# Graph-attention layer: query/key projection on four PSUM banks, with the early row-maximum score pieces started during the projection and thinned out over the value projection

A Trainium2 kernel in raw Bass, reviewed for correctness before it was run.

## The reference

~~~python
import numpy as np
import jax
import jax.numpy as jnp
def _softmax(x, axis=-1):
    return jax.nn.softmax(x, axis=axis)
def _gelu(x):
    return jax.nn.gelu(x, approximate=True)
def _silu(x):
    return jax.nn.silu(x)
def _sigmoid(x):
    return jax.nn.sigmoid(x)
def _layernorm(x, axis=-1, eps=1e-05):
    m = jnp.mean(x, axis=axis, keepdims=True)
    v = jnp.var(x, axis=axis, keepdims=True)
    return (x - m) / jnp.sqrt(v + eps)
def _scatter_add(tgt, idx, src, axis=0):
    return tgt.at[idx].add(src)
def _segment_sum(src, seg, n):
    return jax.ops.segment_sum(src, seg, n)
kernel_name = 'mk_adj_ffn_d2_adj_r2_6200ca'
def setup_inputs(seed: int=0):
    np.random.seed(seed)
    _w = jnp.asarray
    def _rec_inputs():
        import jax
        import jax.numpy as jnp
        _gk = jax.random.key(seed)
        x = -0.0002928 + 1 * jax.random.normal(jax.random.fold_in(_gk, 1), (2048, 256), jnp.float32)
        _a = jax.random.bernoulli(jax.random.fold_in(_gk, 2), 0.000976562, (2048, 2048))
        _a = jnp.logical_or(_a, jnp.swapaxes(_a, -1, -2))
        _a = jnp.logical_or(_a, jnp.eye(2048, dtype=bool))
        _af = _a.astype(jnp.float32)
        adj = _af
        return (x, adj)
    x, adj = _rec_inputs()
    def _L0_gnn_setup():
        import jax, jax.numpy as jnp
        import numpy as np
        N = 4096
        D_IN = 256
        D_OUT = 256
        NEG_BIG = -9000000000000000.0
        key = jax.random.key(seed)
        kx, ka, kw, kb, kn, ke = jax.random.split(key, 6)
        x = jax.random.normal(kx, (N, D_IN), dtype=jnp.float32)
        adj = (jax.random.uniform(ka, (N, N)) > 0.9).astype(jnp.float32)
        stdv = 1.0 / np.sqrt(D_OUT)
        weight = jax.random.uniform(kw, (D_IN, D_OUT), minval=-stdv, maxval=stdv, dtype=jnp.float32)
        bias = jax.random.uniform(kb, (D_OUT,), minval=-stdv, maxval=stdv, dtype=jnp.float32)
        node_w = jax.random.uniform(kn, (D_IN, 1), minval=-1.0, maxval=1.0, dtype=jnp.float32)
        stdv_e = 1.0 / np.sqrt(D_IN)
        edge_w = jax.random.uniform(ke, (D_IN, D_IN), minval=-stdv_e, maxval=stdv_e, dtype=jnp.float32)
        return {'x': x, 'adj': adj, 'weight': weight, 'bias': bias, 'node_w': node_w, 'edge_w': edge_w}
    _L0_gnn_all = _L0_gnn_setup()
    _L0_gnn_in = {k: v for k, v in _L0_gnn_all.items() if k in ('weight', 'bias', 'node_w', 'edge_w')}
    del _L0_gnn_all
    def _L0_ffn_setup():
        import jax, jax.numpy as jnp
        import numpy as np
        B, T, H = (8, 4096, 256)
        E, R = (4, 16)
        SCALE = 0.04
        key = jax.random.key(seed)
        ks = jax.random.split(key, 7)
        return {'x': jax.random.normal(ks[0], (B, T, H), jnp.float32), 'gate_w': jax.random.normal(ks[1], (E, H), jnp.float32) * SCALE, 'thr_w': jax.random.normal(ks[2], (1, H), jnp.float32) * SCALE, 'fc1_w': jax.random.normal(ks[3], (E, H, H), jnp.float32) * SCALE, 'lora_A': jax.random.normal(ks[4], (E, H, R), jnp.float32) * SCALE, 'lora_B': jax.random.normal(ks[5], (E, R, H), jnp.float32) * SCALE, 'fc2_w': jax.random.normal(ks[6], (E, H, H), jnp.float32) * SCALE}
    _L0_ffn_all = _L0_ffn_setup()
    _L0_ffn_in = {k: v for k, v in _L0_ffn_all.items() if k in ('gate_w', 'thr_w', 'fc1_w', 'lora_A', 'lora_B', 'fc2_w')}
    del _L0_ffn_all
    def _L1_gnn_setup():
        import jax, jax.numpy as jnp
        import numpy as np
        N = 2048
        INPUT_DIM = 256
        KEY_DIM = 64
        OUT_DIM = 256
        N_HEADS = 8
        IDENTITY_BIAS = 0.01
        MASK_VAL = 1e+16
        def _xavier(key, shape, gain=np.sqrt(2.0)):
            std = gain * np.sqrt(2.0 / (shape[-2] + shape[-1]))
            return jax.random.normal(key, shape, dtype=jnp.float32) * np.float32(std)
        key = jax.random.key(seed)
        kx, ka, kk, kq, kv, ko = jax.random.split(key, 6)
        node_matrix = jax.random.normal(kx, (N, INPUT_DIM), dtype=jnp.float32)
        adjacency_matrix = jax.random.bernoulli(ka, 0.01, (N, N)).astype(jnp.float32)
        Wks = _xavier(kk, (N_HEADS, INPUT_DIM, KEY_DIM))
        Wqs = _xavier(kq, (N_HEADS, INPUT_DIM, KEY_DIM))
        Wvs = _xavier(kv, (N_HEADS, INPUT_DIM, KEY_DIM))
        Wo = _xavier(ko, (N_HEADS, KEY_DIM, OUT_DIM))
        return {'node_matrix': node_matrix, 'adjacency_matrix': adjacency_matrix, 'Wks': Wks, 'Wqs': Wqs, 'Wvs': Wvs, 'Wo': Wo}
    _L1_gnn_all = _L1_gnn_setup()
    _L1_gnn_in = {k: v for k, v in _L1_gnn_all.items() if k in ('Wks', 'Wqs', 'Wvs', 'Wo')}
    del _L1_gnn_all
    def _L1_ffn_setup():
        import jax, jax.numpy as jnp
        import numpy as np
        B, S, D_IN, D_OUT, K = (4, 2048, 256, 256, 8)
        key = jax.random.key(seed)
        k1, k2, k3, k4 = jax.random.split(key, 4)
        scale_w = 1.0 / np.sqrt(D_IN)
        return {'x': jax.random.normal(k1, (B, S, D_IN), dtype=jnp.float32), 'expert_weights': jax.random.normal(k2, (K, D_OUT, D_IN), dtype=jnp.float32) * scale_w, 'expert_biases': jax.random.normal(k3, (K, D_OUT), dtype=jnp.float32) * 0.02, 'mixer_w': jax.random.normal(k4, (K, D_IN), dtype=jnp.float32) * scale_w, 'mixer_b': jnp.zeros((K,), dtype=jnp.float32)}
    _L1_ffn_all = _L1_ffn_setup()
    _L1_ffn_in = {k: v for k, v in _L1_ffn_all.items() if k in ('expert_weights', 'expert_biases', 'mixer_w', 'mixer_b')}
    del _L1_ffn_all
    return {'x': x, 'adj': adj, 'L0_gnn_weight': _L0_gnn_in['weight'], 'L0_gnn_bias': _L0_gnn_in['bias'], 'L0_gnn_node_w': _L0_gnn_in['node_w'], 'L0_gnn_edge_w': _L0_gnn_in['edge_w'], 'L0_ffn_gate_w': _L0_ffn_in['gate_w'], 'L0_ffn_thr_w': _L0_ffn_in['thr_w'], 'L0_ffn_fc1_w': _L0_ffn_in['fc1_w'], 'L0_ffn_lora_A': _L0_ffn_in['lora_A'], 'L0_ffn_lora_B': _L0_ffn_in['lora_B'], 'L0_ffn_fc2_w': _L0_ffn_in['fc2_w'], 'L1_gnn_Wks': _L1_gnn_in['Wks'], 'L1_gnn_Wqs': _L1_gnn_in['Wqs'], 'L1_gnn_Wvs': _L1_gnn_in['Wvs'], 'L1_gnn_Wo': _L1_gnn_in['Wo'], 'L1_ffn_expert_weights': _L1_ffn_in['expert_weights'], 'L1_ffn_expert_biases': _L1_ffn_in['expert_biases'], 'L1_ffn_mixer_w': _L1_ffn_in['mixer_w'], 'L1_ffn_mixer_b': _L1_ffn_in['mixer_b']}
def reference(x, adj, L0_gnn_weight, L0_gnn_bias, L0_gnn_node_w, L0_gnn_edge_w, L0_ffn_gate_w, L0_ffn_thr_w, L0_ffn_fc1_w, L0_ffn_lora_A, L0_ffn_lora_B, L0_ffn_fc2_w, L1_gnn_Wks, L1_gnn_Wqs, L1_gnn_Wvs, L1_gnn_Wo, L1_ffn_expert_weights, L1_ffn_expert_biases, L1_ffn_mixer_w, L1_ffn_mixer_b):
    import jax
    import jax.numpy as jnp
    def _L0_gnn_ref(x, adj, weight, bias, node_w, edge_w):
        import jax, jax.numpy as jnp
        import numpy as np
        N = 4096
        D_IN = 256
        D_OUT = 256
        NEG_BIG = -9000000000000000.0
        node_att = jax.nn.softmax(x @ node_w, axis=0)
        h = x @ edge_w
        e = h @ h.T
        e = jnp.where(adj > 0, e, NEG_BIG)
        edge_att = jax.nn.softmax(e, axis=1)
        combined_att = node_att * edge_att
        support = x @ weight
        output = adj * combined_att @ support
        return output + bias
    def _L0_ffn_ref(x, gate_w, thr_w, fc1_w, lora_A, lora_B, fc2_w):
        import jax, jax.numpy as jnp
        import numpy as np
        B, T, H = (8, 4096, 256)
        E, R = (4, 16)
        SCALE = 0.04
        b, t, h = x.shape
        e = gate_w.shape[0]
        xf = x.reshape(-1, h)
        gate_logits = jax.nn.softmax(xf @ gate_w.T, axis=-1)
        thresholds = jax.nn.sigmoid(xf @ thr_w.T) * (1.0 / e)
        adapted = gate_logits - thresholds
        selected = (adapted >= 0).astype(xf.dtype)
        weights = adapted * selected
        wsum = jnp.sum(weights, axis=-1, keepdims=True)
        wsum = jnp.where(wsum == 0, jnp.ones_like(wsum), wsum)
        weights = weights / wsum
        hidden = jax.nn.relu(jnp.einsum('ni,ehi->neh', xf, fc1_w))
        lo = jnp.einsum('neh,ehr->ner', hidden, lora_A)
        lo = jnp.einsum('ner,ero->neo', lo, lora_B)
        expert_out = jnp.einsum('neo,edo->ned', lo, fc2_w)
        out = jnp.einsum('ne,ned->nd', weights, expert_out)
        return out.reshape(b, t, h)
    def _L1_gnn_ref(node_matrix, adjacency_matrix, Wks, Wqs, Wvs, Wo):
        import jax, jax.numpy as jnp
        import numpy as np
        N = 2048
        INPUT_DIM = 256
        KEY_DIM = 64
        OUT_DIM = 256
        N_HEADS = 8
        IDENTITY_BIAS = 0.01
        MASK_VAL = 1e+16
        def _xavier(key, shape, gain=np.sqrt(2.0)):
            std = gain * np.sqrt(2.0 / (shape[-2] + shape[-1]))
            return jax.random.normal(key, shape, dtype=jnp.float32) * np.float32(std)
        n = node_matrix.shape[0]
        kd = Wks.shape[-1]
        eye = jnp.eye(n, dtype=node_matrix.dtype)
        adj = jnp.maximum(adjacency_matrix, eye)
        q = jnp.einsum('nd,hdk->hnk', node_matrix, Wqs)
        k = jnp.einsum('nd,hdk->hnk', node_matrix, Wks)
        v = jnp.einsum('nd,hdk->hnk', node_matrix, Wvs)
        scores = jnp.einsum('hqk,hmk->hqm', q, k) * kd ** (-0.5)
        scores = scores + IDENTITY_BIAS * eye - MASK_VAL * (1.0 - adj)
        att = jax.nn.softmax(scores, axis=-1)
        return jnp.einsum('hqm,hmk,hko->qo', att, v, Wo)
    def _L1_ffn_ref(x, expert_weights, expert_biases, mixer_w, mixer_b):
        import jax, jax.numpy as jnp
        import numpy as np
        B, S, D_IN, D_OUT, K = (4, 2048, 256, 256, 8)
        logits = jnp.einsum('bsi,ki->bsk', x, mixer_w) + mixer_b
        coeffs = jax.nn.softmax(logits, axis=-1)
        expert_out = jnp.einsum('bsi,koi->bsko', x, expert_weights)
        y = jnp.einsum('bsk,bsko->bso', coeffs, expert_out)
        y = y + jnp.einsum('bsk,ko->bso', coeffs, expert_biases)
        return y
    x = x + _L0_gnn_ref(_layernorm(x, axis=-1), adj, L0_gnn_weight, L0_gnn_bias, L0_gnn_node_w, L0_gnn_edge_w)
    x = x + _L0_ffn_ref(_layernorm(x, axis=-1)[None], L0_ffn_gate_w, L0_ffn_thr_w, L0_ffn_fc1_w, L0_ffn_lora_A, L0_ffn_lora_B, L0_ffn_fc2_w)[0]
    x = x + _L1_gnn_ref(_layernorm(x, axis=-1), adj, L1_gnn_Wks, L1_gnn_Wqs, L1_gnn_Wvs, L1_gnn_Wo)
    x = x + _L1_ffn_ref(_layernorm(x, axis=-1)[None], L1_ffn_expert_weights, L1_ffn_expert_biases, L1_ffn_mixer_w, L1_ffn_mixer_b)[0]
    return x
_drawn_inputs = setup_inputs
def setup_inputs(seed=0):
    import zlib
    import numpy as np
    out = dict(_drawn_inputs(seed))
    spreads = {'L1_ffn_mixer_b': (0.0, 0.8)}
    factors = {'L0_gnn_weight': 4.903,
     'L0_gnn_node_w': 3.407,
     'L0_ffn_thr_w': 8.0,
     'L1_ffn_expert_biases': 8.0}
    for name, (base, spread) in spreads.items():
        noise = np.random.default_rng([zlib.crc32(name.encode()), seed]).standard_normal(out[name].shape)
        drawn = base * np.exp(spread * noise) if base else spread * noise
        out[name] = jnp.asarray(drawn.astype(out[name].dtype))
    for name, factor in factors.items():
        out[name] = (out[name] * factor).astype(out[name].dtype)
    return out
~~~

## The kernel before

This version passed the check below.

Parts that the change does not touch are left out, as marked.

~~~python
from contextlib import ExitStack, contextmanager
import numpy as np
import concourse.bass as bass
from concourse import mybir
F32 = mybir.dt.float32
F16 = mybir.dt.float16
BF16 = mybir.dt.bfloat16
ALU = mybir.AluOpType
ACT = mybir.ActivationFunctionType
AX = mybir.AxisListType
RMAX = bass.bass_isa.ReduceOp.max
RADD = bass.bass_isa.ReduceOp.add
P = 128
STAGES = 4
class Tally:
    def __init__(self, eng, sem):
        self.eng, self.sem, self.n = eng, sem, 0
    def add(self, ins):
        ins.then_inc(self.sem, 1)
        self.n = self.n + 1
        return ins
    def wait(self):
# ... lines 23 to 35 left out
def gnn_moe_program(nc, x, adj, w_gnn0, g_bias, w_ffn0, lora_a, lora_bt, fc2, w_gnn1, wo, w_ffn1, expert_biases, mixer_b, out):
    N, D = x.shape
    NT = N // P
    HT = NT // 2
    QT = NT // 4
    KD = D // P
    C = 512
    NCH = N // C
    TPC = C // P
    E, _, R = lora_a.shape
    ER = E * R
    HD = 64
    H = wo.shape[0] // HD
    KC = H * HD // P
    NE = expert_biases.shape[0]
    EPS = 1e-5
    WS = 64.0
    MASKED = -1e16
    SCALE = float(HD) ** -0.5
    EYE_A, EYE_B = product_pair(0.01 / SCALE)
    with ExitStack() as ctx:
        def sem(name):
            return ctx.enter_context(nc.semaphore(name))
        def sems(name, n):
            return [sem(f"{name}{i}") for i in range(n)]
        def sb(name, shape, dt=F32):
            return ctx.enter_context(nc.sbuf_tensor(name, shape, dt))
        X = sb("X", [P, NT, D])
        MASK = sb("MASK", [P, NT, N], BF16)
# ... lines 65 to 71 left out
        XT = [(xt_low[:, 0], xt_low[:, 1])] * 3 + [(xt_area(81)[:, 0], xt_area(81)[:, 1])]
# ... lines 73 to 76 left out
        W = [weights(104, 109, KD, D + D + 1), weights(104, 112.25, KD, E * D + E + 1), weights(83, 49, KD, 3 * H * HD),
             weights(8, 81, KC, D), weights(16, 33, KD, NE * D + NE)]
        W_OF = (0, 1, 2, 4)
        PIECES = 3
        SPLITS = (1, 2, 3, 4, 4 + PIECES)
# ... lines 82 to 84 left out
        PROJECTED = ((0, 3), (3, 5), (5, 7), (7, 8))
# ... lines 86 to 89 left out
        PROB = [area(48 + 8 * s, N) for s in range(2)]
        PTh, PTl = ([area(64 + 8 * s + 4 * part, N // 2, F16) for s in range(2)] for part in range(2))
        ADJ = [area(80 + 8 * s, N) for s in range(2)]
        MROW = [area(96 + 4 * s, N // 2, BF16) for s in range(2)]
        HID = area(16, E * KD * C).rearrange("p (o n) -> p o n", o=E * KD)
        FC2 = area(66, E * KD * D).rearrange("p (o n) -> p o n", o=E * KD)
        BT = area(74, E * KD * ER).rearrange("p (o n) -> p o n", o=E * KD)
        LA = area(76, E * KD * ER).rearrange("p (o n) -> p o n", o=E * KD)
        MM = area(78, D)
        LOWT = area(79, C)
        GX = area(32, NT * P).rearrange("p (t n) -> p t n", t=NT)
        GT = area(40, N)
        VW = 2 * HD + 1
        V = area(16.25, NT * H * VW // 2, F16).rearrange("p (t h d) -> p t h d", t=NT, h=H)
        QKS = [[area(97 + 8 * s + 4 * q, N // 2, F16) for q in range(2)] for s in range(2)]
        ATT = area(49, NT * H * HD).rearrange("p (t n) -> p t n", t=NT)
        KS, QD, QL, KO = ([area(81 + 16 * s + 4 * q, N // 2, F16) for s in range(2)] for q in range(4))
        PF = [area(113 + 2 * s, C) for s in range(4)]
        PH = [area(s, C // 2, F16) for s in range(4)]
        PL = [area(4 + s, C // 2, F16) for s in range(4)]
        MJUNK = [area(12 + b, C // 2, BF16) for b in range(2)]
        MJUNK0 = [area(66 + b, C // 2, BF16) for b in range(2)]
        ATh, ATl = ([area(2 * part + s, C // 2, F16) for s in range(2)] for part in range(2))
        BIAS_ROWS = (0, 32, 64)
        BSTAGE = area(101, D)
        BB = area(97, D // 2, F16)
        GX1 = area(50, NT * P).rearrange("p (t n) -> p t n", t=NT)
        GT1 = area(58, N // 2, F16)
        XN = [area(62 + 2 * s, 2 * D).rearrange("p (t d) -> p t d", t=2) for s in range(2)]
# ... lines 119 to 125 left out
        STATS = sb("STATS", [P, NT, 6])
        small = sb("small", [P, 7, NT])
        MEAN, VAR, RSTD, SD, TA, TB, NMR = (small[:, i, :] for i in range(7))
        ZC = sb("ZC", [P, NT])
        NATT = sb("NATT", [P, NT])
        zs = sb("zs", [P, 8])
        MX = sb("MX", [P, 2, NCH])
        NMX = sb("NMX", [P, 2])
        RSUM = sb("RSUM", [P, 2])
        RSC = sb("RSC", [P, 4])
        LG = sb("LG", [P, NT, 8])
        GW = sb("GW", [P, NT, 8])
        GS = sb("GS", [P, 4, NT])
        MQ = sb("MQ", [P, TPC, NCH])
        MQ0 = sb("MQ0", [P, TPC * (NCH - 1), NCH])
        MR = sb("MR", [P, TPC])
        MNEG = sb("MNEG", [P, 2, TPC])
        RD = sb("RD", [P, TPC])
        OC = area(14, TPC * VW).rearrange("p (q d) -> p q d", q=TPC)
        idle_cells = sb("idle_cells", [P, NT])
        ST_BANKS, O_BANKS, MAX_BANKS = (0, 1, 4, 7), (2, 3), (5, 6)
        QK = nc.dram_tensor("qk_scratch", [2, 2, H, HD, N], F16).ap()
        PS = [ctx.enter_context(nc.psum_tensor(f"PS{b}", [P, C], F32)) for b in range(8)]
# ... lines 149 to 172 left out
        qk_psum, qk_high, qk_low, qk_stored = sem("qk_psum"), sem("qk_high"), sems("qk_low", 2), sems("qk_stored", 2)
        stack_in, row_ones = sems("stack_in", 2), sem("row_ones")
        rmax_psum, rmax_read = sems("rmax_psum", 2), sems("rmax_read", 2)
        rmax_ready, rneg_ready, rrow_psum, rrow_ready = (sem(n) for n in ("rmax_ready", "rneg_ready", "rrow_psum", "rrow_ready"))
        st_ready, exp_done, pv_done = sems("st_ready", 4), sems("exp_done", 4), sems("pv_done", 4)
        pl_ready, att_ready = sems("pl_ready", 4), sem("att_ready")
        v_high = sems("v_high", 2)
        rden_ready, att_read, halves_added = sem("rden_ready"), sems("att_read", 2), sem("halves_added")
        at_psum, ath_ready, atl_ready = sems("at_psum", 2), sems("ath_ready", 2), sems("atl_ready", 2)
        wo_psum, wo_read = sems("wo_psum", 2), sems("wo_read", 2)
        gtl_ready = sem("gtl_ready")
        y_psum, y_read = sem("y_psum"), sems("y_read", 4)
        bias_psum, bias_read = sem("bias_psum"), sem("bias_read")
        stored = sem("stored")
        start_at_one = [*mask_ready, *xn_transposed, *xl_ready, *hl_ready, *z_copied, *e_read, *ptl_ready, *o_read, *o_ready,
                        *mask_stored, *nmax_ready, *hid_ready, *f0_read, *qk_low, *qk_stored, *v_read, *rmax_read, *exp_done,
                        *att_read, att_ready, *pv_done, *at_psum, *ath_ready, *atl_ready, *wo_read, *wo_psum, *y_read, low_ready, bias_read]
        block = ctx.enter_context(nc.Block())
        x_tiles = x.rearrange("(t p) d -> p t d", p=P)
        out_tiles = out.rearrange("(t p) d -> p t d", p=P)
        adj_tiles = adj.rearrange("(t p) n -> t p n", p=P)
        LAST_CHUNK, FIRST_CHUNKS = range(NCH - 1, NCH), range(NCH - 1)
        LAG = 3
        SHIFT = 7
        ROW_AT = SHIFT + 2
        def maxima_piece(ic, j):
            if j < SHIFT:
                return 3, ic > 0, (ic - 1) % NCH, NT - SHIFT + j
            return 4, True, ic, j - SHIFT
        @block.sync
        def _(sp):
            def load_weights(layer, w):
                sp.dma_start(W[layer][0], w.rearrange("(k p) n -> p k n", p=P)).then_inc(w_in, 16)
            for half in range(2):
                tiles = slice(half * HT, (half + 1) * HT)
                sp.dma_start(X[:, tiles, :], x_tiles[:, tiles, :]).then_inc(x_in[half], 16)
            load_weights(0, w_gnn0)
            sp.dma_start(gbias[:, :], g_bias.rearrange("(a d) -> a d", a=1).to_broadcast([P, D])).then_inc(small_in, 16)
            sp.dma_start(mbias[:, :], mixer_b.rearrange("(a d) -> a d", a=1).to_broadcast([P, NE])).then_inc(small_in, 16)
            def adjacency(it):
                for s in range(2):
                    sp.wait_ge(mask_ready[s], it + 1)
                    sp.dma_start(ADJ[s], adj_tiles[2 * it + s, :, :]).then_inc(adj_in[s], 16)
                for s in range(2):
                    sp.wait_ge(mask_ready[s], it + 2)
                    sp.dma_start(MASK[:, 2 * it + s, :], MROW[s]).then_inc(mask_stored[s], 16)
            adjacency(0)
            sp.wait_ge(z_max, 1)
# ... lines 221 to 241 left out
            if cut(2):
                return
            def store_pair(pair):
                for q in range(2):
                    sp.wait_ge(qk_low[q], NCH * pair + NCH + 1)
                    for part in range(2):
                        sp.dma_start(QK[q, part, bass.ds(2 * pair, 2), :, :].rearrange("h d n -> (h d) n"),
                                     QKS[q][part]).then_inc(qk_stored[q], 16)
            def load_stack(h, s):
                for tile, at, q, part in ((KS, 0, 1, 0), (KS, HD, 1, 1), (QD, 0, 0, 0), (QD, HD, 0, 0),
                                          (QL, 0, 0, 1), (KO, 0, 1, 0)):
                    sp.dma_start(tile[s][at:at + HD, :], QK[q, part, h, :, :]).then_inc(stack_in[s], 16)
            store_pair(0)
            for q in range(2):
# ... lines 256 to 262 left out
            with sp.Fori(1, H // 2) as pair:
                for s in range(2):
                    sp.wait_ge(st_ready[3], 32 * pair + 16 * s - 16)
                    load_stack(2 * pair + s, s)
            load_weights(3, wo)
# ... lines 268 to 273 left out
            for row in BIAS_ROWS:
                sp.dma_start(BSTAGE[row:row + NE, :], expert_biases).then_inc(small_in, 16)
            with sp.Fori(0, NT) as t:
                sp.wait_ge(bias_read, t + 2)
# ... lines 278 to 280 left out
        def _(pool):
# ... lines 282 to 288 left out
            for s in range(2):
                pool.wait_ge(xn_transposed[s], QT + 1)
            nc.gpsimd.tensor_tensor(X[:, :, :], X[:, :, :], gbias[:, :].unsqueeze(1).to_broadcast([P, NT, D]),
                                    ALU.add).then_inc(bias_added, 1)
# ... lines 293 to 353 left out
        def _(pe):
# ... lines 355 to 393 left out
            with pe.Fori(0, QT) as it:
                for r in range(4):
                    s = r % 2
                    pe.wait_ge(z_copied[s], 2 * it + 1)
                    split_product(PS[4 + r][:, 0:D + 1], lambda a, k: xt[a][:, k, bass.ds((4 * it + r) * P, P)],
                                  lambda b, k: w[b][:, k, D:2 * D + 1]).then_inc(sup_psum[s], 1)
            def edge_scores(t, chunks):
                for c in chunks:
                    pe.wait_ge(e_read[c], t + 1)
                    split_product(PS[c][:, :], lambda a, k: (HTh, HTl)[a][:, k, bass.ds(t * P, P)],
                                  lambda b, k: (HTh, HTl)[b][:, k, c * C:(c + 1) * C]).then_inc(e_ready[c], 1)
            def edge_output(it, s, next_tile):
                t = 2 * it + s
# ... lines 407 to 448 left out
            def narrow_products(bank, first, cols):
                def pair_of_tiles(n):
                    for t in (2 * n, 2 * n + 1):
                        split_product(PS[bank][:, t * cols:(t + 1) * cols], lambda a, k: xt[a][:, k, t * P:(t + 1) * P],
                                      lambda b, k: w[b][:, k, first:first + cols]).then_inc(lg_ready, 1)
                return pair_of_tiles
            transpose_nodes(1, narrow_products(2, E * D, E + 1))
# ... lines 456 to 460 left out
            LOW_LAG = 2
            def hidden(c, o):
                b = o % 4
                pe.wait_ge(hid_ready[b], 2 * c + o // 4 + 1)
                split_product(PS[4 + b][:, :], lambda a, k: w[a][:, k, o * P:(o + 1) * P],
                              lambda bb, k: xt[bb][:, k, bass.ds(c * C, C)]).then_inc(hid_psum[b], 1)
            def adapter(c, o):
                pe.wait_ge(hid_ready[o % 4], 2 * c + o // 4 + 2)
# ... lines 469 to 481 left out
            def gates_transposed():
                pe.wait_ge(gx_ready, 1)
                for g in range(NCH):
# ... lines 485 to 488 left out
                    last.then_inc(gt_psum[g % 2], 1)
            def expert_chunk(c, before):
                for o in range(E * KD):
                    hidden(c, o)
                    if o >= LOW_LAG:
                        adapter(c, o - LOW_LAG)
                    elif before is not None:
                        adapter(before, E * KD + o - LOW_LAG)
                    if o == 4 and before is not None:
                        expert_outputs(before)
            expert_chunk(0, None)
            gates_transposed()
            pe.wait_ge(gt_ready, NCH)
            with pe.Fori(1, NCH) as c:
                expert_chunk(c, c - 1)
            for o in range(E * KD - LOW_LAG, E * KD):
                adapter(NCH - 1, o)
            expert_outputs(NCH - 1)
            if STAGES < 3:
                return
            pe.wait_ge(x_ready, 2)
            transpose_nodes(2)
            xt, w = XT[2], W[2][1:]
            with pe.Fori(0, H // 2) as pair:
                for q in range(2):
                    pe.wait_ge(qk_low[q], NCH * pair + 1)
                    for c in range(NCH):
                        b = NCH * q + c
                        split_product(PS[b][:, :], lambda a, k: w[a][:, k, bass.ds(q * H * HD + pair * P, P)],
                                      lambda bb, k: xt[bb][:, k, c * C:(c + 1) * C]).then_inc(qk_psum, 1)
            for q in range(2):
                pe.wait_ge(qk_low[q], NCH * H // 2 + 1)
            STEP = NCH * (NCH - 1)
            def early_piece(n):
                return n // (NCH - 1), n // NCH, n % NCH
            pe.wait_ge(stack_in[0], 96)
            with pe.Fori(0, QT) as it:
                for v in range(TPC):
                    t, s = TPC * it + v, v % 2
                    pe.wait_ge(v_read[s], 2 * it + v // 2 + 1)
                    split_product(PS[s][:, :], lambda a, k: xt[a][:, k, bass.ds(t * P, P)],
                                  lambda b, k: w[b][:, k, 2 * H * HD:3 * H * HD]).then_inc(v_psum[s], 1)
                    for n in range(STEP):
                        beside, i, c = early_piece(n)
                        if beside == v:
                            b = (n + 1) % 2
                            pe.wait_ge(rmax_read[b], STEP // 2 * it + n // 2 + 1)
                            pe.matmul(PS[MAX_BANKS[b]][:, :], QD[0][:, bass.ds(((NCH - 1) * it + i) * P, P)],
                                      KS[0][:, c * C:(c + 1) * C], start=True, stop=True).then_inc(rmax_psum[b], 1)
            def max_scores(n, s, g, q, rows_out, after=ROW_AT - SHIFT + 1):
                b, i, c = (q + 1) % 2, g * TPC + q // NCH, q % NCH
                pe.wait_ge(rmax_read[b], n * 8 + q // 2 + 1)
                if q == after:
                    pe.wait_ge(rrow_ready, rows_out)
                pe.matmul(PS[MAX_BANKS[b]][:, :], QD[s][:, i * P:(i + 1) * P], KS[s][:, c * C:(c + 1) * C],
                          start=True, stop=True).then_inc(rmax_psum[b], 1)
            def max_row(n, parity, read):
                pe.wait_ge(rneg_ready, n + 1)
                pe.wait_ge(rmax_read[0], read)
                for r in range(TPC):
                    last = pe.matmul(PS[MAX_BANKS[0]][HD:HD + 1, r * P:(r + 1) * P], MNEG[:, parity, r:r + 1], identf[:, :],
                                     start=True, stop=True, skip_group_check=True)
                last.then_inc(rrow_psum, 1)
            def scores(u, s, ic, j):
                b = j % 4
                if j == 0:
                    pe.wait_ge(rrow_ready, u + 1)
                pe.wait_ge(exp_done[b], u * 4 + j // 4 + 1)
                ps, cols, keys = PS[ST_BANKS[b]], slice(ic * C, (ic + 1) * C), slice(j * P, (j + 1) * P)
                pe.matmul(ps[:, :], KS[s][:, keys], QD[s][:, cols], start=True, stop=False, skip_group_check=True)
# ... lines 559 to 566 left out
            def products(head, u, j):
# ... lines 568 to 576 left out
                last.then_inc(pv_done[j % 4], 1)
            def attend(head, s, ic, before, ahead, row, last):
                u = head * NCH + ic
                for j in range(NT):
# ... lines 581 to 588 left out
                    if ahead is not None and ic == 0 and j == SHIFT:
                        pe.wait_ge(stack_in[1 - s], ahead)
                    if ahead is not None or not next_head:
                        max_scores(u + n, 1 - s if next_head else s, g, q, u + 4)
# ... lines 593 to 597 left out
            for b in range(2):
                pe.wait_ge(v_read[b], HT + 1)
            for g in range(NCH - 1):
                if g:
# ... lines 602 to 647 left out
            def expert_products(t):
                for e in range(NE // 2):
                    pe.wait_ge(y_read[e], t + 1)
                    split_product(PS[e][:, :], lambda a, k: xt[a][:, k, bass.ds(t * P, P)],
                                  lambda b, k: w[b][:, k, e * C:(e + 1) * C]).then_inc(y_psum, 1)
            def bias_product(t):
                pe.wait_ge(bias_read, t + 1)
                pe.matmul(PS[7][:, 0:D], GT1[:, bass.ds(t * P, P)], BB, start=True, stop=True).then_inc(bias_psum, 1)
            expert_products(0)
            pe.wait_ge(gx_ready, 2)
# ... lines 658 to 673 left out
        def _(act):
            def high_weights(layer):
                act.wait_ge(w_in, 16 * (layer + 1))
                act.activation(W[layer][1], W[layer][0], ACT.Copy, scale=WS).then_inc(w_high, 1)
            def high_piece(n):
                act.wait_ge(w_in, 16 * len(W))
                act.activation(piece(W[4][1], n), piece(W[4][0], n), ACT.Copy, scale=WS).then_inc(w_high, 1)
            def transposed_nodes(f):
                act.wait_ge(var_ready, f + 1)
# ... lines 683 to 686 left out
                def normalised(it, s):
                    act.wait_ge(xn_transposed[s], f * QT + it + 1)
                    t = 4 * it + 2 * s + 1
                    act.activation(XN[s][:, 1, :], X[:, t, :], ACT.Identity, scale=RSTD[:, t:t + 1],
# ... lines 691 to 693 left out
                for it in range(QT):
                    for s in range(2):
                        act.wait_ge(xn_transposed[s], f * QT + it + 2)
                        act.activation(XT[f][0][:, :, (2 * it + s) * 2 * P:(2 * it + s + 1) * 2 * P],
                                       PS[s][:, :].rearrange("p (k n) -> p k n", k=KD), ACT.Copy).then_inc(xh_ready[s], 1)
                        if it + 1 < QT:
                            normalised(it + 1, s)
            transposed_nodes(0)
            with act.Fori(0, NCH) as c:
                for o in range(KD):
                    act.wait_ge(h_psum[o], c + 1)
                    act.activation(HTh[:, o, bass.ds(c * C, C)], PS[2 + o][:, :], ACT.Copy, scale=1 / WS).then_inc(hh_ready[o], 1)
            with act.Fori(0, QT) as it:
                for r in range(4):
                    s = r % 2
                    act.wait_ge(sup_psum[s], 2 * it + r // 2 + 1)
                    act.activation(SUPh[:, 4 * it + r, :], PS[4 + r][:, 0:D], ACT.Copy).then_inc(sup_copied[s], 1)
            def edge_exp(it, s):
                act.wait_ge(nmax_ready[s], it + 2)
                act.activation(PROB[s], PROB[s], ACT.Exp, bias=NMX[:, s:s + 1], accum_out=RSUM[:, s:s + 1]).then_inc(p_ready[s], 1)
            def edge_evacuate(it, s):
                for g in range(NCH):
                    act.wait_ge(pt_psum[g % 2], 2 * (2 * it + s) + g // 2 + 1)
                    if g == 0:
                        act.wait_ge(o_ready[s], it + 1)
                    act.activation(PTh[s][:, g * C:(g + 1) * C], PS[4 + g % 2][:, :], ACT.Copy).then_inc(pth_ready[g % 2], 1)
            def mask_row(it, s):
                act.wait_ge(adj_in[s], 16 * (it + 1))
                act.wait_ge(nmax_ready[s], it + 1)
                act.wait_ge(mask_stored[s], 16 * it + 1)
                act.activation(MROW[s], ADJ[s], ACT.Copy, scale=-MASKED, bias=MASKED).then_inc(mask_ready[s], 1)
            for s in range(2):
                mask_row(0, s)
            act.wait_ge(z_neg, 1)
            act.activation(NATT[:, :], ZC[:, :], ACT.Exp, bias=zs[:, 2:3], accum_out=zs[:, 3:4]).then_inc(z_exp, 1)
            with act.Fori(0, HT - 1) as it:
                for s in range(2):
# ... lines 731 to 742 left out
            act.activation(GW[:, :, 0:E], LG[:, :, 0:E], ACT.Exp).then_inc(ex_ready, 1)
            act.activation(GS[:, 3, :], LG[:, :, E], ACT.Exp, scale=-1.0).then_inc(ex_ready, 1)
            act.wait_ge(m_product, 1)
            act.wait_ge(zeroed, 5)
            act.activation(MM[0:ER, :], PS[3][0:ER, 0:D], ACT.Copy).then_inc(m_copied, 1)
            def hidden_relu(c):
                for o in range(E * KD):
                    act.wait_ge(hid_psum[o % 4], 2 * c + o // 4 + 1)
                    act.activation(HID[:, o, :], PS[4 + o % 4][:, :], ACT.Relu, scale=1 / WS).then_inc(hid_ready[o % 4], 1)
            hidden_relu(0)
            for g in range(NCH):
                act.wait_ge(gt_psum[g % 2], g // 2 + 1)
                act.activation(GT[:, g * C:(g + 1) * C], PS[1 + g % 2][:, :], ACT.Copy).then_inc(gt_ready, 1)
            with act.Fori(1, NCH) as c:
                hidden_relu(c)
            if STAGES < 3:
                return
            transposed_nodes(2)
            with act.Fori(0, H // 2) as pair:
                for q in range(2):
                    act.wait_ge(qk_stored[q], 32 * pair + 1)
                    for c in range(NCH):
                        act.wait_ge(qk_psum, 2 * NCH * pair + NCH * q + c + 1)
                        act.activation(QKS[q][0][:, c * C:(c + 1) * C], PS[4 * q + c][:, :], ACT.Copy,
                                       scale=1 / WS).then_inc(qk_high, 1)
            with act.Fori(0, HT) as it:
                for s in range(2):
                    act.wait_ge(v_psum[s], it + 1)
                    act.activation(V[:, 2 * it + s, :, 0:HD], PS[s][:, :].rearrange("p (h d) -> p h d", h=H), ACT.Copy,
                                   scale=1 / WS).then_inc(v_high[s], 1)
            def max_row(s, n, g):
                act.wait_ge(rrow_psum, n + 1)
                act.activation(QL[s][HD:HD + 1, g * C:(g + 1) * C], PS[MAX_BANKS[0]][HD:HD + 1, :], ACT.Copy).then_inc(rrow_ready, 1)
            def exps(head, s, ic, row):
                u = head * NCH + ic
                for j in range(NT):
                    ps = PS[ST_BANKS[j % 4]][:, :]
                    act.wait_ge(st_ready[j % 4], u * 4 + j // 4 + 1)
                    act.wait_ge(pv_done[j % 4], u * 4 + j // 4 + 1)
                    act.activation(PF[j % 4], ps, ACT.Exp, scale=SCALE)
                    act.activation(PH[j % 4], ps, ACT.Exp, scale=SCALE).then_inc(exp_done[j % 4], 1)
                    if j == ROW_AT and row is not None:
                        max_row(s if ic == 0 else 1 - s, row, (ic + 3) % 4)
            for q in range(2):
                act.wait_ge(qk_stored[q], 32 * H // 2 + 1)
# ... lines 788 to 800 left out
            for n, (first, end) in enumerate(PROJECTED):
                with act.Fori(first, end) as it:
                    for s in range(2):
                        act.wait_ge(at_psum[s], it + 2)
                        act.wait_ge(wo_psum[s], it + 1)
                        act.activation(ATh[s], PS[s][:, :], ACT.Copy).then_inc(ath_ready[s], 1)
                if n < PIECES and STAGES > 3:
                    high_piece(n)
            if STAGES > 3:
                act.wait_ge(small_in, 16 * (2 + 1 + 2 * E + len(BIAS_ROWS)))
                act.activation(BB, BSTAGE, ACT.Copy, scale=WS).then_inc(w_high, 1)
            if STAGES < 4:
                return
# ... lines 814 to 816 left out
            for g in range(NCH):
                act.wait_ge(gt_psum[g % 2], NCH // 2 + g // 2 + 1)
                act.activation(GT1[:, g * C:(g + 1) * C], PS[5 + g % 2][:, :], ACT.Copy).then_inc(gt_ready, 1)
        @block.vector
        def _(dve):
# ... lines 822 to 825 left out
            def low_weights(layer):
                dve.wait_ge(w_high, layer + 1)
                stt(out=W[layer][2], in0=W[layer][0], scalar=WS, in1=W[layer][1], op0=ALU.mult,
                    op1=ALU.subtract).then_inc(w_low, 1)
            def low_piece(n):
                dve.wait_ge(w_high, 4 + n + 1)
                stt(out=piece(W[4][2], n), in0=piece(W[4][0], n), scalar=WS, in1=piece(W[4][1], n), op0=ALU.mult,
                    op1=ALU.subtract).then_inc(w_low, 1)
            def stats(t):
                own.add(dve.bn_stats(STATS[:, t, :], X[:, t, :]))
            def layernorm(f):
# ... lines 837 to 845 left out
                own.wait()
                stt(out=VAR, in0=TA, scalar=0.25, in1=TB, op0=ALU.mult, op1=ALU.add).then_inc(var_ready, 1)
                dve.wait_ge(std_ready, f + 1)
                own.add(dve.reciprocal(RSTD, SD))
# ... lines 850 to 857 left out
                own.wait()
                stt(out=NMR, in0=MEAN, scalar=-1.0, in1=RSTD, op0=ALU.mult, op1=ALU.mult).then_inc(rstd_ready, 1)
                def normalised(it, s):
                    dve.wait_ge(xn_transposed[s], f * QT + it + 1)
                    t = 4 * it + 2 * s
                    ts(XN[s][:, 0, :], X[:, t, :], MEAN[:, t:t + 1], RSTD[:, t:t + 1], ALU.subtract,
                       ALU.mult).then_inc(xn_ready[s], 1)
                def low_part(it, s):
                    cols = slice((2 * it + s) * 2 * P, (2 * it + s + 1) * 2 * P)
                    dve.wait_ge(xh_ready[s], f * QT + it + 1)
                    tt(XT[f][1][:, :, cols], PS[s][:, :].rearrange("p (k n) -> p k n", k=KD), XT[f][0][:, :, cols],
                       ALU.subtract).then_inc(xl_ready[s], 1)
                for s in range(2):
                    normalised(0, s)
# ... lines 872 to 920 left out
            def edge_low(s, t, groups=range(NCH)):
                for g in groups:
                    dve.wait_ge(pth_ready[g % 2], 2 * t + g // 2 + 1)
                    tt(PTl[s][:, g * C:(g + 1) * C], PS[4 + g % 2][:, :], PTh[s][:, g * C:(g + 1) * C],
                       ALU.subtract).then_inc(ptl_ready[g % 2], 1)
            def edge_update(it, s, t):
                dve.wait_ge(o_ready[s], it + 2)
# ... lines 928 to 934 left out
                stats(t)
            def edge_step(it, s, t, nodes_left=False):
                edge_max(it + s, 1 - s, t + 1, FIRST_CHUNKS)
                if nodes_left:
# ... lines 939 to 969 left out
            def softmax_shift(n, bias):
# ... lines 971 to 978 left out
                own.wait()
                tt(lg, lg, GS[:, 0, :].unsqueeze(2).to_broadcast([P, NT, n]), ALU.subtract).then_inc(sh_ready, 1)
            def softmax_divide(n):
                own.add(dve.tensor_reduce(GS[:, 0, :], GW[:, :, 0:n], AX.X, ALU.add))
# ... lines 983 to 1010 left out
            dve.wait_ge(zeroed, 5)
            ts(GX[:, :, 0:ER].rearrange("p t (e r) -> p t e r", e=E), GW[:, :, 0:E].unsqueeze(3).to_broadcast([P, NT, E, R]),
               1.0, None, ALU.mult).then_inc(gx_ready, 1)
            dve.wait_ge(gt_ready, NCH)
            with own.loop(NCH, TPC) as c:
                dve.wait_ge(low_psum, c + 1)
                tt(LOWT[0:ER, :], PS[0][0:ER, :], GT[0:ER, bass.ds(c * C, C)], ALU.mult).then_inc(low_ready, 1)
                for s in range(2):
                    dve.wait_ge(f0_psum[s], c + 1)
                    pair = X[:, bass.ds(c * TPC + 2 * s, 2), :]
                    tt(pair, PS[2 + s][:, :].rearrange("p (t d) -> p t d", t=2), pair, ALU.add).then_inc(f0_read[s], 1)
                for s in range(2):
                    dve.wait_ge(f0_read[s], c + 2)
                    for r in range(2):
                        stats(c * TPC + 2 * s + r)
            for s in range(2):
                dve.wait_ge(f0_read[s], NCH + 1)
            dve.nop().then_inc(x_ready, 1)
            if STAGES < 3:
                return
            layernorm(2)
            with dve.Fori(0, H // 2) as pair:
                for q in range(2):
                    dve.wait_ge(qk_stored[q], 32 * pair + 1)
                    for c in range(NCH):
                        b = 4 * q + c
                        dve.wait_ge(qk_high, 2 * NCH * pair + NCH * q + c + 1)
                        stt(out=QKS[q][1][:, c * C:(c + 1) * C], in0=PS[b][:, :], scalar=1 / WS, in1=QKS[q][0][:, c * C:(c + 1) * C],
                            op0=ALU.mult, op1=ALU.subtract).then_inc(qk_low[q], 1)
            dve.wait_ge(eye_cleared, NT)
            for it in range(QT):
                for v in range(TPC):
                    s = v % 2
                    for n in range((NCH - 1) * v, (NCH - 1) * (v + 1)):
                        b, i, c = (n + 1) % 2, n // NCH, n % NCH
                        dve.wait_ge(rmax_psum[b], NCH * (NCH - 1) // 2 * it + n // 2 + 1)
                        rows = (NCH - 1) * it + i
                        dve.tensor_tensor_reduce(out=MJUNK0[b], in0=PS[MAX_BANKS[b]][:, :],
                                                 in1=MASK[:, rows, c * C:(c + 1) * C],
                                                 scale=1.0, scalar=-3e38, op0=ALU.add, op1=ALU.max,
                                                 accum_out=MQ0[:, rows, c:c + 1]).then_inc(rmax_read[b], 1)
                    dve.wait_ge(v_high[s], 2 * it + v // 2 + 1)
                    stt(out=V[:, TPC * it + v, :, HD + 1:VW], in0=PS[s][:, :].rearrange("p (h d) -> p h d", h=H), scalar=1 / WS,
                        in1=V[:, TPC * it + v, :, 0:HD], op0=ALU.mult, op1=ALU.subtract).then_inc(v_read[s], 1)
            def row_max(n, g, qs):
                for q in qs:
                    b, i, c = (q + 1) % 2, g * TPC + q // NCH, q % NCH
                    dve.wait_ge(rmax_psum[b], n * 8 + q // 2 + 1)
                    take_waits(q)
                    dve.tensor_tensor_reduce(out=MJUNK[b], in0=PS[MAX_BANKS[b]][:, :], in1=MASK[:, i, c * C:(c + 1) * C],
                                             scale=1.0, scalar=-3e38, op0=ALU.add, op1=ALU.max,
                                             accum_out=MQ[:, q // NCH, c:c + 1]).then_inc(rmax_read[b], 1)
            def row_negate(n, parity, quarters=MQ):
                if not isinstance(n, int) or n >= 2:
                    dve.wait_ge(rrow_psum, n - 1)
                for b in range(2):
                    dve.wait_ge(rmax_read[b], n * 8 + 9)
                if not isinstance(n, int) or n >= 1:
                    dve.wait_ge(rneg_ready, n)
                dve.tensor_reduce(MR[:, :], quarters[:, :, :], AX.X, ALU.max).then_inc(rmax_ready, 1)
                dve.wait_ge(rmax_ready, n + 1)
                ts(MNEG[:, parity, :], MR[:, :], -1.0, None, ALU.mult).then_inc(rneg_ready, 1)
            def low_probs(u, j):
                dve.wait_ge(exp_done[j % 4], u * 4 + j // 4 + 2)
                tt(PL[j % 4], PF[j % 4], PH[j % 4], ALU.subtract).then_inc(pl_ready[j % 4], 1)
            def take_outputs(u):
                dve.wait_ge(pv_done[3], u * 4 + 5)
# ... lines 1078 to 1081 left out
                for b in range(2):
                    dve.wait_ge(att_read[b], u + 2)
                dve.reciprocal(RD[:, :], OC[:, :, HD]).then_inc(rden_ready, 1)
            for g in range(NCH - 1):
                row_negate(g, g % 2, MQ0[:, g * TPC:(g + 1) * TPC, :])
            row_max(NCH - 1, NCH - 1, range(NT - SHIFT))
            def attend(head, ic, before, ahead, last):
                u = head * NCH + ic
                for j in range(NT):
# ... lines 1091 to 1110 left out
            def heads_low(it, s):
                dve.wait_ge(ath_ready[s], it + 2)
                tt(ATl[s], PS[s][:, :], ATh[s], ALU.subtract).then_inc(atl_ready[s], 1)
            def heads_added(it, s):
                t = 2 * it + s
# ... lines 1116 to 1141 left out
            stt(out=BB[low, :], in0=BSTAGE[low, :], scalar=WS, in1=BB[low, :], op0=ALU.mult,
                op1=ALU.subtract).then_inc(w_low, 1)
            dve.wait_ge(lg_ready, 2 * NT)
            softmax_shift(NE, mbias[:, :])
# ... lines 1146 to 1182 left out
def kernel(x, adj, L0_gnn_weight, L0_gnn_bias, L0_gnn_node_w, L0_gnn_edge_w, L0_ffn_gate_w, L0_ffn_thr_w, L0_ffn_fc1_w,
# ... lines 1184 to 1207 left out
    ins = {name: nc.dram_tensor(name, a.shape, mybir.dt.from_np(a.dtype), kind="ExternalInput").ap()
           for name, a in arrays.items()}
    out = nc.dram_tensor("y", arrays["x"].shape, F32, kind="ExternalOutput").ap()
# ... lines 1211 to 1214 left out
~~~

## The change

The query and key projections of a head pair now share PSUM banks 0 to 3 instead of taking all eight, so banks 5 and 6 are free for row-maximum scores of head 0. From the third pair on, one score piece follows each projection chunk, which places 16 of the 48 early pieces there. The other 32 go two per tile beside the value projection, where there used to be three. This evens out the load between the tensor and vector engines without changing the values.

~~~diff
--- before.py
+++ after.py
@@ -190,8 +190,9 @@
         block = ctx.enter_context(nc.Block())
         x_tiles = x.rearrange("(t p) d -> p t d", p=P)
         out_tiles = out.rearrange("(t p) d -> p t d", p=P)
         adj_tiles = adj.rearrange("(t p) n -> t p n", p=P)
+        EARLY = 2
         LAST_CHUNK, FIRST_CHUNKS = range(NCH - 1, NCH), range(NCH - 1)
         LAG = 3
         SHIFT = 7
         ROW_AT = SHIFT + 2
@@ -508,34 +509,39 @@
                 return
             pe.wait_ge(x_ready, 2)
             transpose_nodes(2)
             xt, w = XT[2], W[2][1:]
-            with pe.Fori(0, H // 2) as pair:
+            def early_piece(row, c, n, before):
+                b = (n + 1) % 2
+                pe.wait_ge(rmax_read[b], before + n // 2 + 1)
+                pe.matmul(PS[MAX_BANKS[b]][:, :], QD[0][:, bass.ds(row * P, P)], KS[0][:, c * C:(c + 1) * C],
+                          start=True, stop=True).then_inc(rmax_psum[b], 1)
+            def project_pair(pair, pieces):
                 for q in range(2):
-                    pe.wait_ge(qk_low[q], NCH * pair + 1)
                     for c in range(NCH):
-                        b = NCH * q + c
-                        split_product(PS[b][:, :], lambda a, k: w[a][:, k, bass.ds(q * H * HD + pair * P, P)],
+                        if q == 1:
+                            pe.wait_ge(qk_low[0], NCH * pair + c + 2)
+                        elif not isinstance(pair, int) or pair > 0:
+                            pe.wait_ge(qk_low[1], NCH * pair + c - 2)
+                        split_product(PS[c][:, :], lambda a, k: w[a][:, k, bass.ds(q * H * HD + pair * P, P)],
                                       lambda bb, k: xt[bb][:, k, c * C:(c + 1) * C]).then_inc(qk_psum, 1)
+                        if pieces:
+                            early_piece(2 * (pair - EARLY) + q, c, c, NCH * (pair - EARLY) + 2 * q)
+            for pair in range(EARLY):
+                project_pair(pair, False)
+            pe.wait_ge(stack_in[0], 96)
+            with pe.Fori(EARLY, H // 2) as pair:
+                project_pair(pair, True)
             for q in range(2):
                 pe.wait_ge(qk_low[q], NCH * H // 2 + 1)
-            STEP = NCH * (NCH - 1)
-            def early_piece(n):
-                return n // (NCH - 1), n // NCH, n % NCH
-            pe.wait_ge(stack_in[0], 96)
             with pe.Fori(0, QT) as it:
                 for v in range(TPC):
                     t, s = TPC * it + v, v % 2
                     pe.wait_ge(v_read[s], 2 * it + v // 2 + 1)
                     split_product(PS[s][:, :], lambda a, k: xt[a][:, k, bass.ds(t * P, P)],
                                   lambda b, k: w[b][:, k, 2 * H * HD:3 * H * HD]).then_inc(v_psum[s], 1)
-                    for n in range(STEP):
-                        beside, i, c = early_piece(n)
-                        if beside == v:
-                            b = (n + 1) % 2
-                            pe.wait_ge(rmax_read[b], STEP // 2 * it + n // 2 + 1)
-                            pe.matmul(PS[MAX_BANKS[b]][:, :], QD[0][:, bass.ds(((NCH - 1) * it + i) * P, P)],
-                                      KS[0][:, c * C:(c + 1) * C], start=True, stop=True).then_inc(rmax_psum[b], 1)
+                    for n in (2 * v, 2 * v + 1):
+                        early_piece(TPC + 2 * it + n // NCH, n % NCH, n, NT // 2 + NCH * it)
             def max_scores(n, s, g, q, rows_out, after=ROW_AT - SHIFT + 1):
                 b, i, c = (q + 1) % 2, g * TPC + q // NCH, q % NCH
                 pe.wait_ge(rmax_read[b], n * 8 + q // 2 + 1)
                 if q == after:
@@ -762,9 +768,9 @@
                 for q in range(2):
                     act.wait_ge(qk_stored[q], 32 * pair + 1)
                     for c in range(NCH):
                         act.wait_ge(qk_psum, 2 * NCH * pair + NCH * q + c + 1)
-                        act.activation(QKS[q][0][:, c * C:(c + 1) * C], PS[4 * q + c][:, :], ACT.Copy,
+                        act.activation(QKS[q][0][:, c * C:(c + 1) * C], PS[c][:, :], ACT.Copy,
                                        scale=1 / WS).then_inc(qk_high, 1)
             with act.Fori(0, HT) as it:
                 for s in range(2):
                     act.wait_ge(v_psum[s], it + 1)
@@ -1028,31 +1034,36 @@
             dve.nop().then_inc(x_ready, 1)
             if STAGES < 3:
                 return
             layernorm(2)
-            with dve.Fori(0, H // 2) as pair:
+            def early_max(row, c, n):
+                b = (n + 1) % 2
+                dve.wait_ge(rmax_psum[b], n // 2 + 1)
+                dve.tensor_tensor_reduce(out=MJUNK0[b], in0=PS[MAX_BANKS[b]][:, :], in1=MASK[:, row, c * C:(c + 1) * C],
+                                         scale=1.0, scalar=-3e38, op0=ALU.add, op1=ALU.max,
+                                         accum_out=MQ0[:, row, c:c + 1]).then_inc(rmax_read[b], 1)
+            def low_pair(pair, pieces):
                 for q in range(2):
                     dve.wait_ge(qk_stored[q], 32 * pair + 1)
                     for c in range(NCH):
-                        b = 4 * q + c
+                        if pieces:
+                            row = 2 * (pair - EARLY) + q
+                            early_max(row, c, NCH * row + c)
                         dve.wait_ge(qk_high, 2 * NCH * pair + NCH * q + c + 1)
-                        stt(out=QKS[q][1][:, c * C:(c + 1) * C], in0=PS[b][:, :], scalar=1 / WS, in1=QKS[q][0][:, c * C:(c + 1) * C],
-                            op0=ALU.mult, op1=ALU.subtract).then_inc(qk_low[q], 1)
+                        stt(out=QKS[q][1][:, c * C:(c + 1) * C], in0=PS[c][:, :], scalar=1 / WS,
+                            in1=QKS[q][0][:, c * C:(c + 1) * C], op0=ALU.mult, op1=ALU.subtract).then_inc(qk_low[q], 1)
+            with dve.Fori(0, EARLY) as pair:
+                low_pair(pair, False)
             dve.wait_ge(eye_cleared, NT)
-            for it in range(QT):
-                for v in range(TPC):
-                    s = v % 2
-                    for n in range((NCH - 1) * v, (NCH - 1) * (v + 1)):
-                        b, i, c = (n + 1) % 2, n // NCH, n % NCH
-                        dve.wait_ge(rmax_psum[b], NCH * (NCH - 1) // 2 * it + n // 2 + 1)
-                        rows = (NCH - 1) * it + i
-                        dve.tensor_tensor_reduce(out=MJUNK0[b], in0=PS[MAX_BANKS[b]][:, :],
-                                                 in1=MASK[:, rows, c * C:(c + 1) * C],
-                                                 scale=1.0, scalar=-3e38, op0=ALU.add, op1=ALU.max,
-                                                 accum_out=MQ0[:, rows, c:c + 1]).then_inc(rmax_read[b], 1)
-                    dve.wait_ge(v_high[s], 2 * it + v // 2 + 1)
-                    stt(out=V[:, TPC * it + v, :, HD + 1:VW], in0=PS[s][:, :].rearrange("p (h d) -> p h d", h=H), scalar=1 / WS,
-                        in1=V[:, TPC * it + v, :, 0:HD], op0=ALU.mult, op1=ALU.subtract).then_inc(v_read[s], 1)
+            for pair in range(EARLY, H // 2):
+                low_pair(pair, True)
+            for t in range(NT):
+                for n in (2 * t, 2 * t + 1):
+                    early_max(TPC + n // NCH, n % NCH, NT + n)
+                s = t % 2
+                dve.wait_ge(v_high[s], t // 2 + 1)
+                stt(out=V[:, t, :, HD + 1:VW], in0=PS[s][:, :].rearrange("p (h d) -> p h d", h=H), scalar=1 / WS,
+                    in1=V[:, t, :, 0:HD], op0=ALU.mult, op1=ALU.subtract).then_inc(v_read[s], 1)
             def row_max(n, g, qs):
                 for q in qs:
                     b, i, c = (q + 1) % 2, g * TPC + q // NCH, q % NCH
                     dve.wait_ge(rmax_psum[b], n * 8 + q // 2 + 1)
~~~

## The check

The check is the build for the chip, then a run in the instruction-level simulator with its race detector on. The run must end, and the outputs must be finite and agree with the reference within bounds. The ways it can end:

A. it passes
B. a data race: two accesses to the same memory (SBUF, PSUM or DRAM) that nothing orders, a PSUM bank conflict among them
C. a semaphore race: a wait that different increments can meet, or an increment or clear that is not ordered with a wait and can change what the wait sees
D. deadlock or hang: instructions wait on each other for ever, whether the build finds the cycle, the simulator stops, or the run times out
E. NaN or inf turns up in an output or on the way
F. wrong values: finite, but they differ from the reference by more than the check allows
G. a read of memory that was never written or still holds another tile's data, or an access out of bounds
H. the build refuses the kernel: no space, an operand or instruction that the hardware rules do not allow, or a check of the builder such as low-precision accumulation
I. the chip stops the program with an error

## The review, before the run

Constants: N=2048, NT=16, NCH=TPC=4, H=8, so 4 pairs; EARLY=2. `qk_low` and `rmax_read` start at one; `rmax_psum` and `qk_psum` start at zero.

**Banks 0–3, now shared by q=0 and q=1.**
- PE writes, ACT reads after `qk_psum`, and DVE reads after `qk_high`.
- For q=1 the bank's last reader is (pair, 0, c). Its increment brings `qk_low[0]` to 1+4·pair+c+1, and the wait is `NCH * pair + c + 2`. Equal.
- For q=0 the last reader is (pair−1, 1, c), which gives 4·pair+c−2. The wait is the same.
- ACT's read is covered transitively, because DVE waits for `qk_high` first.
- Pair 0, q=0 has no wait, but the old wait there was met from the start. `x_ready` and the low half of the transposes order the earlier readers.
- ACT and DVE both use `PS[c]`, and the `qk_psum` order (pair, q, c) is unchanged.

**Banks 5 and 6.** The projection no longer touches banks 4–7. The Trainium skill's PSUM page makes two engines on one bank and quadrant an error, so this separation matters. The earlier users were the FFN hidden products, which finished before `x_ready`.

**Piece counts.**
- Projection: 2 pairs × 2 × 4 = 16 pieces, global m=8(pair−2)+4q+c. PE waits for `before + n // 2 + 1` = 4(pair−2)+2q+c//2+1 = m//2+1.
- Value phase: m=16+8it+n, and PE waits for 8+4it+n//2+1 = m//2+1.
- DVE passes `NCH * row + c`, then `NT + n`, so it waits for the same m//2+1. The parity of b agrees on both sides.
- The total is 48, or 24 per bank. The later `n * 8 + ...` waits at n=3 still fit.

**Rows.** PE uses 2(pair−2)+q (0–3), then 4+2it+n//4 (4–11). DVE uses the same rows. `MQ0` has 12 rows, all four chunks of each are filled, and `row_negate` reads them in fours as before.

**Engine order.**
- PE issues product c, then piece c. DVE takes piece c, then the low part of c.
- Product c+1 needs only the opposite q's chunk, already drained, so there is no cycle.
- In the value phase, product t needs `v_read` of t−2, and DVE blocks only on pieces following product t. `v_high[s]` ≥ t//2+1 matches ACT's order.

**`stack_in[0]` ≥ 96, now before pairs 2 and 3.**
- This hangs if SP loads head 0 only after every pair is stored. That line is not shown.
- `store_pair(0)` stands apart, followed by a `for q` loop and seven hidden lines. A wait on pair 0, `load_stack(0, 0)`, the store loop, the final waits and `load_stack(1, 1)` fill those lines exactly.
- The layout agrees: stack 0 occupies 81–97, clear of `QKS` at 97–113, while stack 1 overlaps `QKS` and must wait for all stores.
- Six DMAs of 16 make 96, so a partial load cannot pass the wait.

**`eye_cleared` ≥ NT, now before DVE's pairs 2 and 3.** It is safe unless the Pool queue first waits for later stores, for instance to write the ones row in `KO[1]`. The Pool code is hidden. Clearing the diagonal needs `MASK`, complete since layer 0, so it most likely comes early.

**SBUF reuse.** `MJUNK0` lies at 66–68, past `XN` (62–66) and `W[2]`'s halves (49–61). Its earlier users had finished before `x_ready`. Successive writes to `MJUNK0[b]` are ordered through `rmax_read`, PE and `rmax_psum`. `W[2][0]` staging at 83–95 is dead before the stack load, as in the old version.

**Build.** `bass.ds` already receives both ints and loop values. Loops starting above zero and subtraction in wait values are already used. `STEP` and the old `early_piece` have no visible remaining use.

**Numerics.** Operands, mask and maxima are the same; only the timing moves.

The least trusted place is the pair of hoisted waits, `stack_in[0]` and `eye_cleared`, whose producers are in hidden code.

A 85%, B 4%, C 1%, D 6%, E 0.5%, F 1%, G 1%, H 1%, I 0.5%.

Forecast: A.

## The result

The version passed the check.

## Which parts matter

Each of these was run through the same check:

- the change without its part at lines 1036 to 1054 (from `b = 4 * q + c`) of the kernel before: deadlocked ("DeadlockException: Deadlock detected! / simulate(): machine quiescent with 53 timeline(s) still parked — deadlock: /   core 0 I-10787: parked on SemWait { wait: SyncWait { sync_type: semaphore, id: 207, ant_name: Some("rmax_psum1"), wait_mode: sem_ge_imm, wait_value: Some(1), wait_reg: None }, receive_overhead_ns: 7 }")

## Why

**Banks 0 to 3 are handed over by exact counts.** PE now writes both halves of a pair into `PS[c]`.
- For q=1 it waits for `qk_low[0]` to reach `NCH * pair + c + 2`. That semaphore starts at one and holds 1 + 4·pair + c + 1 after DVE's low part of (pair, 0, c), the bank's last reader.
- For q=0 the last reader is (pair−1, 1, c), which brings `qk_low[1]` to 1 + 4(pair−1) + c + 1 = 4·pair + c − 2, the value PE waits for.
- ACT's read is covered because DVE waits for `qk_high` first.

With `- 3` in place of `- 2`, the wait for pair 1, chunk 0 would be 1 and met from the start. PE could then write bank 0 while DVE still read it (not run).

**Banks 5 and 6 carry the same piece number on both engines.** With m = 8(pair−2) + 4q + c during the projection and m = 16 + n over the value tiles (n counted over all of them, 0 to 31), PE waits for `rmax_read` and DVE for `rmax_psum` at m//2 + 1; the first starts at one and the second at zero. They also pick the same bank by parity, the same row and the same chunk. That gives 16 + 32 = 48 pieces, 24 per bank, so the later waits `n * 8 + q // 2 + 1` starting at n = 3 still begin at 25. A slip in `before` or in `TPC + n // NCH` on one engine only would shift a wait or combine scores with another row's mask (not run).

**PE and DVE do not wait in a circle.** In PE's order, product (pair, q, c) comes before its piece. In DVE's order, the piece comes before the low part of the same chunk. PE's next product needs a low part whose own piece, where it has one, PE issued earlier, so the waits between the two here point back in the other engine's order.

**The run with a part left out.** It keeps the new heading `def low_pair(pair, pieces):` but has the old lines from `b = 4 * q + c` to the end of the value loop, which contain no call of `low_pair`. Its body is then never executed, so DVE issues no query/key low part.
- The holder, in PE's order: pair 0 issues its four q=0 products without a wait on `qk_low`, then needs `qk_low[0]` at 2 for the first q=1 product. The value stays at 1. All score pieces come later in PE's order.
- The waiter, in DVE's order: after `eye_cleared`, its next wait is the old piece n=0, which needs `rmax_psum[1]` at 1. This matches the reported `rmax_psum1` with `wait_value: Some(1)`.

So DVE waits for a piece that PE issues only after low parts DVE never makes. The run shows that PE's new order cannot go on without DVE's query/key low parts. It does not set the complete old DVE loop against the new PE code, and it tests no single count.

**The two earlier waits.** `stack_in[0]` at 96 now comes before pair 2 on PE, and `eye_cleared` at 16 before pair 2 on DVE. The passing run ended, so both are met there. The deadlocked run supports the second further: if the reported wait is the one named above, DVE had already passed `eye_cleared` with no low part made. In that case the Pool queue did not need the query/key stores to clear the diagonal.

**Not settled.** No run varies a wait value, a bank or a row alone, so the margin at each of those lines rests on the arithmetic. Whether the engines' load became more even is not shown either.

## On a chip

The pass gives no chip timing, so any gain from starting the pieces earlier stays open. The Trainium skill's PSUM page says two engines on one bank and quadrant at once raise an error and corrupt reads. Here the semaphore counts in the code keep PE, ACT and DVE apart on `PS[c]` and on `MAX_BANKS`, but no chip run is shown.

## The review in hindsight

The forecast was right. The deciding steps were the counts for the shared banks ("The wait is the same.") and the common piece number m on both engines.

The review named the two hoisted waits as the least trusted place. The passing run closes both, and the run with the part left out supports the `eye_cleared` half if the reported wait is DVE's old piece n=0, since DVE then stops beyond `eye_cleared` without any query/key low part made.

One phrase is loose: "Product c+1 needs only the opposite q's chunk, already drained, so there is no cycle." The chunk need not be drained when PE reaches the wait. What excludes a cycle is that the needed low part, and any piece DVE takes before it, belong to products PE issued earlier. The conclusion stands.

## What to carry to other kernels

When two uses that had separate PSUM banks are folded onto the same banks, name the last reader of each bank for every chunk and compute the semaphore value its increment gives, including the start value. When work moves between loops, number the pieces once across all loops, check that both engines use the same piece number, bank and row, and derive each wait value from that number and its semaphore's start value. Then place each wait in both engines' code order: the run with part of DVE's half put back to the old text stopped because PE's next product needed low parts that DVE never issued.
